# A change to a kernel

A Trainium2 kernel in raw Bass. Each change is traced through the code before it is run; then its result is given, and at the end why.

## The inputs

The reference program's inputs, by name, type and shape:

~~~text
x: float32 [6250, 256]
src: int32 [200000]
dst: int32 [200000]
edge_weight: float32 [200000]
L0_gnn_weight: float32 [256, 256]
L0_gnn_bias: float32 [256]
L0_mix_Wq: float32 [256, 256]
L0_mix_bq: float32 [256]
L0_mix_Wk: float32 [256, 256]
L0_mix_bk: float32 [256]
L0_mix_Wv: float32 [256, 256]
L0_mix_bv: float32 [256]
L0_mix_Wo: float32 [256, 256]
L0_mix_bo: float32 [256]
L0_mix_W1: float32 [256, 1024]
L0_mix_b1: float32 [1024]
L0_mix_W2: float32 [1024, 256]
L0_mix_b2: float32 [256]
L0_mix_ln1_g: float32 [256]
L0_mix_ln1_b: float32 [256]
L0_mix_ln2_g: float32 [256]
L0_mix_ln2_b: float32 [256]
L0_ffn_gamma: float32 [256]
L0_ffn_beta: float32 [256]
L0_ffn_Wr: float32 [256, 8]
L0_ffn_br: float32 [8]
L0_ffn_W1: float32 [8, 256, 512]
L0_ffn_b1: float32 [8, 512]
L0_ffn_W2: float32 [8, 512, 256]
L0_ffn_b2: float32 [8, 256]
~~~

## The kernel

This version passes the check below. Parts that the changes do not touch are left out, as marked.

~~~python
import concourse.bass as bass
from concourse import mybir
from contextlib import ExitStack
F32 = mybir.dt.float32
F32R = mybir.dt.float32r
I32 = mybir.dt.int32
U32 = mybir.dt.uint32
ALU = mybir.AluOpType
ACT = mybir.ActivationFunctionType
ds = bass.ds
P = 128
N = 6250
NE = 200000
D = 256
KC = D // P
NH = 8
DH = D // NH
FF = 1024
FC = FF // P
E = 8
H = 512
HC = H // P
EPS = 1e-5
NB = -(-N // P)
LASTN = N - (NB - 1) * P
GB = 4
FULL = NB // GB
assert NB == FULL * GB + 1
EC = -(-NE // P)
TAILE = NE - (P - 1) * EC
SH = 8
SCAT_STEPS = -(-EC // (2 * SH))
ECP = SCAT_STEPS * 2 * SH
GT = 4
GS = GT * P
NG = (P * EC + GS * NB) // GS
HALF_G = 2
GATHER_STEPS = -(-NG // (2 * HALF_G))
NG = GATHER_STEPS * 2 * HALF_G
NT = NG * GT
HT = HALF_G * GT
CARRY = 2 * HALF_G
ZERO_DMAS = 16
STATB = 7
assert NB % STATB == 0
def wait(eng, sem, value, passed=None):
    eng.wait_ge(sem, value)
def wait_apart(eng, sem, value, passed):
    eng.wait_ge(sem, value)
    eng.sem_inc(passed, 1)
class Chain:
    def __init__(self, eng, sem, passed=None):
        self.eng, self.sem, self.base, self.off, self.k, self.passed = eng, sem, 0, 0, 0, passed
    def __call__(self, ins, apart=False):
        self.k += 1
        ins.then_inc(self.sem, 1)
        (wait_apart if apart else wait)(self.eng, self.sem, self.off + (self.base + self.k), self.passed)
    def turn(self, i, per):
        self.base, self.off, self.k = self.base + self.k, i * per, 0
    def end_turn(self, per):
        assert self.k == per, (self.k, per)
    def after(self, turns, per):
        self.base, self.off, self.k = self.base + turns * per, 0, 0
def over_groups(eng, chain, per, body):
    if chain is not None:
        chain.turn(0, 0)
    with eng.Fori(0, FULL) as g:
        if chain is not None:
            chain.off, chain.k = g * per, 0
        body(g, GB)
        if chain is not None:
            chain.end_turn(per)
    if chain is not None:
        chain.after(FULL, per)
    body(FULL, 1)
LO_CREDIT, GELU_CREDIT, DOWN_CREDIT, READ_CREDIT = 2, 1, 2 * GB, GB
PREPARE_SEQ = 4 + 2 + 3 + 4 + 4
def over_pairs(eng, chain, per, body):
    assert FULL % 2 == 0
    if chain is not None:
        chain.turn(0, 0)
    with eng.Fori(0, FULL // 2 - 1) as i:
        if chain is not None:
            chain.off, chain.k = i * per, 0
        over_pairs.turn = i
        for k in range(2):
            body(i * 2 + k, k, GB, GB)
        if chain is not None:
            chain.end_turn(per)
    if chain is not None:
        chain.after(FULL // 2 - 1, per)
    body(FULL - 2, 0, GB, GB)
    body(FULL - 1, 1, GB, 1)
    body(FULL, 0, 1, 0)
def program(nc, x, src, dst, edge_weight, gnn_w, gnn_b, Wq, bq, Wk, bk, Wv, bv, Wo, bo,
            W1, b1, W2, b2, ln1_g, ln1_b, ln2_g, ln2_b, gamma, beta, Wr, br, eW1, eb1, eW2, eb2, out):
    support = nc.dram_tensor("support", (NB * P, D), F32).ap()
    slots = nc.dram_tensor("slots", (P * NT + (ECP - EC) * P, 4), F32).ap()
    xnb = nc.dram_tensor("xnb", (NB * P, D), F32).ap()
    resid = nc.dram_tensor("resid", (NB * P, D), F32).ap()
    agg = nc.dram_tensor("agg", ((NB + NG) * P, D), F32).ap()
    ctx = ExitStack()
    with ctx:
        def sem(name):
            return ctx.enter_context(nc.semaphore(name))
        def alloc(stack, name, shape, dt=F32):
            return stack.enter_context(nc.sbuf_tensor(name, shape, dt))
        ident = alloc(ctx, "ident", [P, P])
        iota_row = alloc(ctx, "iota_row", [P, P])
        ones = alloc(ctx, "ones", [P, P])
        eps_col = alloc(ctx, "eps_col", [P, 1])
        ps = [ctx.enter_context(nc.psum_tensor(f"ps{i}", [P, 512], F32)) for i in range(8)]
        early = ExitStack()
        R = alloc(early, "R", [P, NB, D])
        mv = alloc(early, "mv", [P, NB, 2])
        rstd = alloc(early, "rstd", [P, NB])
        rec = alloc(early, "rec", [P, ECP, 4])
        pos_i = alloc(early, "pos_i", [P, ECP], I32)
        cnt = alloc(early, "cnt", [P, NB])
        base = alloc(early, "base", [P, NB])
# ... lines 121 to 125 left out
        iota_g = alloc(early, "iota_g", [P, NG])
        keep = alloc(early, "keep", [P, NG])
        dest_f = alloc(early, "dest_f", [P, NG])
        dest_i = alloc(early, "dest_i", [P, NG], I32)
# ... lines 130 to 132 left out
        st_rec = [alloc(early, f"st_rec{h}", [P, SH, 4]) for h in range(2)]
        st_pos = [alloc(early, f"st_pos{h}", [P, SH], I32) for h in range(2)]
        st_tab = [alloc(early, f"st_tab{h}", [P, HT, 4]) for h in range(2)]
        big = alloc(early, "big", [P, 2, HT, D])
        rows = [big[:, h, :, :] for h in range(2)]
        uT = big[:, :, :, :].rearrange("p h t d -> p (h t d)").rearrange("p (f t) -> p f t", f=FC)
        mid = alloc(early, "mid", [P, 2, HT * P])
        hot = [mid[:, h, :].rearrange("p (t n) -> p t n", t=HT) for h in range(2)]
        xn = mid[:, 0, :].rearrange("p (t d) -> p t d", t=GB)
        xnT = mid[:, 1, :].rearrange("p (c t) -> p c t", c=KC)
        carry = alloc(early, "carry", [P, CARRY, D])
        wg_sb = alloc(early, "wg_sb", [P, KC, D])
        wkv_sb = alloc(early, "wkv_sb", [P, KC, 2 * D])
# ... lines 146 to 159 left out
        ksum = alloc(early, "ksum", [P, KC])
        ksel = alloc(early, "ksel", [P, KC, P])
        stats = alloc(early, "stats", [P, STATB, 6])
        smv = alloc(early, "smv", [P, STATB, 2])
        gmv = alloc(early, "gmv", [P, GB, 2])
        grs = alloc(early, "grs", [P, GB])
        edge = ExitStack()
        hi = alloc(edge, "hi", [P, EC])
        ea = alloc(edge, "ea", [P, EC])
        eb = alloc(edge, "eb", [P, EC])
        ec = alloc(edge, "ec", [P, EC])
        gflags = ea[:, 0:3 * NG].rearrange("p (k g) -> p k g", k=3)
        edge.close()
        qneg = alloc(early, "qneg", [P, KC, GB * P])
        qphi = alloc(early, "qphi", [P, KC, GB * P])
        attnT = alloc(early, "attnT", [P, KC, GB * P])
        h1 = alloc(early, "h1", [P, GB, D])
        tmp = alloc(early, "tmp", [P, GB, D])
# ... lines 178 to 211 left out
        consts = sem("consts")
# ... lines 213 to 225 left out
        flags_summed = sem("flags_summed")
        pos_done = sem("pos_done")
        dest_done = sem("dest_done")
# ... lines 229 to 266 left out
        mix_done = sem("mix_done")
        tab_in = [sem(f"tab_in{h}") for h in range(2)]
        gathered = [sem(f"gathered{h}") for h in range(2)]
        hot_done = [sem(f"hot_done{h}") for h in range(2)]
        summed = [sem(f"summed{h}") for h in range(2)]
        carried = sem("carried")
        agg_stored = [sem(f"agg_stored{c}") for c in range(CARRY)]
        xnb_ready = sem("xnb_ready")
        xnb_stored = sem("xnb_stored")
        resid_stored = sem("resid_stored")
        late_in = sem("late_in")
        stage_in = [sem(f"stage_in{k}") for k in range(2)]
        whi_done = sem("whi_done")
# ... lines 280 to 302 left out
        MIXW_DMAS = 18
        LATE_DMAS = 6
        block = ctx.enter_context(nc.Block())
        @block.sync
        def _(sp):
# ... lines 308 to 319 left out
                sp.dma_start(row_b[:, n, :], a.partition_broadcast(P)).then_inc(mixw_in, 16)
            sp.dma_start(bkv_b[:, 0:D], bk.partition_broadcast(P)).then_inc(mixw_in, 16)
            sp.dma_start(bkv_b[:, D:2 * D], bv.partition_broadcast(P)).then_inc(mixw_in, 16)
            with nc.allow_non_contiguous_dma(reason="bias columns, a few kilobytes"):
                sp.dma_start(bq_col[:, :], bq.rearrange("(c p) -> p c", p=P)).then_inc(mixw_in, 16)
                sp.dma_start(b1_col[:, :], b1.rearrange("(c p) -> p c", p=P)).then_inc(mixw_in, 16)
            sp.wait_ge(pos_done, 1)
            def stage(it, h):
                col = it * (2 * SH) + h * SH
                sp.dma_start(st_rec[h][:, :, :], rec[:, ds(col, SH), :]).then_inc(staged[h], 16)
                sp.dma_start(st_pos[h][:, :], pos_i[:, ds(col, SH)]).then_inc(staged[h], 16)
            for h in range(2):
                stage(0, h)
            with sp.Fori(1, SCAT_STEPS) as it:
                for h in range(2):
                    sp.wait_ge(scattered[h], it * (16 * SH))
                    stage(it, h)
            for h in range(2):
                sp.wait_ge(scattered[h], SCAT_STEPS * 16 * SH)
            table = slots[0:P * NT, :].rearrange("(p t) c -> p t c", p=P)
            def load_slots(it, h):
                sp.dma_start(st_tab[h][:, :, :], table[:, ds(it * (2 * HT) + h * HT, HT), :]).then_inc(tab_in[h], 16)
            for h in range(2):
                load_slots(0, h)
            with sp.Fori(1, GATHER_STEPS) as it:
                for h in range(2):
                    sp.wait_ge(gathered[h], it * (16 * HT))
                    sp.wait_ge(hot_done[h], it)
                    load_slots(it, h)
            sp.wait_ge(carried, NG)
            for h in range(2):
                sp.wait_ge(gathered[h], GATHER_STEPS * 16 * HT)
            for c in range(CARRY):
                sp.wait_ge(agg_stored[c], NG // CARRY * 16)
            sp.wait_ge(resid_stored, 16 * (FULL + 1))
            sp.wait_ge(xnb_stored, 16 * (FULL + 1))
            for n, a in enumerate((gamma, beta)):
                sp.dma_start(lrow_b[:, n, :], a.partition_broadcast(P)).then_inc(late_in, 16)
            sp.dma_start(br_b[:, :], br.partition_broadcast(P)).then_inc(late_in, 16)
            sp.dma_start(eb2_sb[:, :], eb2).then_inc(late_in, 16)
# ... lines 360 to 364 left out
                    sp.wait_ge(wlo_done, 2 * (e - 1) + 1)
                sp.dma_start(work[:, 2 * (e % 2), :].rearrange("p (c n) -> p c n", c=KC),
                             eW1[e, :, :].rearrange("(c p) n -> p c n", p=P)).then_inc(stage_in[e % 2], 16)
                sp.dma_start(work[:, 2 * (e % 2) + 1, :].rearrange("p (c n) -> p c n", c=HC),
                             eW2[e, :, :].rearrange("(c p) n -> p c n", p=P)).then_inc(stage_in[e % 2], 16)
            sp.wait_ge(wlo_done, 2 * E + 1)
            def store_group(g, k, nb):
                sp.wait_ge(down_read, g * (E * GB) + (E * nb + READ_CREDIT))
                if nb == GB:
                    sp.dma_start(out[ds(g * (GB * P), GB * P), :].rearrange("(t p) d -> p t d", p=P),
                                 y[k]).then_inc(out_stored[k], 16)
                else:
                    sp.dma_start(out[g * (GB * P):N, :], y[k][0:LASTN, 0, :]).then_inc(out_stored[k], 16)
            def load_group(n, k, nb, before):
                row = n * (GB * P)
                if before:
                    sp.wait_ge(zt_done, n * KC)
                for to, a in ((ag, agg), (xb, xnb)):
                    sp.dma_start(to[:, 0:nb, :], a[ds(row, nb * P), :].rearrange("(t p) d -> p t d", p=P)).then_inc(group_in[k], 16)
                if before == 2:
                    sp.wait_ge(out_stored[k], (n // 2 if isinstance(n, int) else before_pairs[0]) * 16)
                sp.dma_start(y[k][:, 0:nb, :], resid[ds(row, nb * P), :].rearrange("(t p) d -> p t d", p=P)).then_inc(group_in[k], 16)
            before_pairs = [0]
            load_group(0, 0, GB, 0)
# ... lines 389 to 398 left out
            store_group(FULL, 0, 1)
            sp.wait_ge(out_stored[0], 16 * (FULL // 2 + 1))
            sp.wait_ge(out_stored[1], 16 * (FULL // 2))
        @block.gpsimd
        def _(pool):
# ... lines 404 to 410 left out
                                   pattern=[[1, P]], channel_multiplier=-1))
            bv3 = blockones[:, :].rearrange("p (h d) -> p h d", d=DH)
            seq(pool.affine_select(out=bv3, in_=ones[:, :].rearrange("p (h d) -> p h d", d=DH), compare_op=ALU.is_ge,
                                   fill=0.0, base=0, pattern=[[-DH, P // DH], [0, DH]], channel_multiplier=1))
            pool.affine_select(out=bv3, in_=bv3, compare_op=ALU.is_ge, fill=0.0, base=DH - 1,
                               pattern=[[DH, P // DH], [0, DH]], channel_multiplier=-1).then_inc(consts, 1)
            if ECP > EC:
                pool.iota(pos_i[:, EC:ECP], [[P, ECP - EC]], base=P * NT, channel_multiplier=1).then_inc(consts, 1)
            pool.wait_ge(slots_zero, 16 * ZERO_DMAS)
            with pool.Fori(0, SCAT_STEPS) as it:
                for h in range(2):
                    wait_apart(pool, staged[h], it * 32 + 32, pool_passed)
                    for j in range(SH):
                        pool.indirect_dma_start(
                            out=slots, out_offset=bass.IndirectOffsetOnAxis(ap=st_pos[h][:, j:j + 1], axis=0),
                            in_=st_rec[h][:, j, :], in_offset=None).then_inc(scattered[h], 16)
            pool.wait_ge(sup_stored, 16 * (FULL + 1))
            def gather(it, h):
                wait_apart(pool, tab_in[h], it * 16 + 16, pool_passed)
                for j in range(HT):
                    pool.indirect_dma_start(
                        out=rows[h][:, j, :], out_offset=None, in_=support,
                        in_offset=bass.IndirectOffsetOnAxis(ap=st_tab[h][:, j, 0:1].bitcast(I32), axis=0)
                    ).then_inc(gathered[h], 16)
            pool.wait_ge(mix_done, FULL + 1)
            for h in range(2):
                gather(0, h)
            with pool.Fori(1, GATHER_STEPS) as it:
                for h in range(2):
                    pool.wait_ge(summed[h], it * HALF_G)
                    gather(it, h)
        @block.tensor
        def _(pe):
            pe.wait_ge(consts, 1)
            pe.wait_ge(counts_done, 1)
            pe.matmul(ps[6][:, 0:NB], lhsT=tri[:, :], rhs=cnt[:, :], start=True, stop=True)
            pe.matmul(ps[6][:, 64:64 + NB], lhsT=ones[:, :], rhs=cnt[:, :], start=True, stop=True)
            pe.matmul(ps[6][0:NB, 128:129], lhsT=cnt[:, :], rhs=ones[:, 0:1], start=True, stop=True).then_inc(sums_ready, 1)
            pe.wait_ge(gb_done, 1)
            pe.matmul(ps[5][0:NB, 0:1], lhsT=tri[0:NB, 0:NB], rhs=gcol[0:NB, 0:1], start=True, stop=True).then_inc(sg_ready, 1)
            pe.wait_ge(flags_done, 1)
            for k, bank in enumerate((6, 7, 5)):
                last = pe.matmul(ps[bank][:, 0:NG], lhsT=ones[0:NB, :], rhs=gflags[0:NB, k, :], start=True, stop=True)
            last.then_inc(flags_summed, 1)
            pe.wait_ge(dest_done, 1)
            def transposes(nb, source, banks, done):
                for c in range(KC):
                    for j in range(nb):
                        last = pe.transpose(ps[banks[c]][:, j * P:(j + 1) * P], source[:, j, c * P:(c + 1) * P], ident[:, :])
                last.then_inc(done, 1)
# ... lines 461 to 467 left out
                def products(j):
                    if j >= 2:
                        pe.wait_ge(kv_read, g * GB + (j - 1))
                        pe.wait_ge(sup_read, g * GB + (j - 1))
                    for c in range(KC):
                        last = pe.matmul(ps[2 + j % 2][:, :], lhsT=xnT[:, c, j * P:(j + 1) * P], rhs=wkv_sb[:, c, :],
                                         start=(c == 0), stop=(c == KC - 1))
                    last.then_inc(kv_done, 1)
                    for c in range(KC):
                        last = pe.matmul(ps[4 + j % 2 * 2][:, 0:D], lhsT=xnT[:, c, j * P:(j + 1) * P],
                                         rhs=wg_sb[:, c, :], start=(c == 0), stop=(c == KC - 1))
                    last.then_inc(sup_done, 1)
                def accumulate(j):
                    pe.wait_ge(kphi_done, g * GB + (j + 1))
                    for c in range(KC):
                        last = pe.matmul(ps[5][:, c * (P + 4):c * (P + 4) + P + 1], lhsT=kphi[0:rowsn, j % 2, c * P:(c + 1) * P],
                                         rhs=vaug[0:rowsn, j % 2, c, 0:P + 1], start=False, stop=False, skip_group_check=True)
                    last.then_inc(acc_done, 1)
# ... lines 486 to 490 left out
            over_groups(pe, None, 0, pass1)
            pe.matmul(ps[5][:, 0:2 * (P + 4)], lhsT=zeros[:, 0:P], rhs=zeros[:, 0:2 * (P + 4)], start=False, stop=True).then_inc(kvacc_done, 1)
            pe.wait_ge(kvbd_done, 1)
            def pass2(g, nb):
                T = nb * P
# ... lines 496 to 531 left out
            def sum_half(it, h, wait_free):
                pe.wait_ge(hot_done[h], it + 1)
                pe.wait_ge(gathered[h], it * (16 * HT) + 16 * HT)
                for q in range(HALF_G):
                    c = h * HALF_G + q
                    if wait_free:
                        pe.wait_ge(carried, it * CARRY + (c + 1 - CARRY))
                    for t in range(GT):
                        k = q * GT + t
                        last = pe.matmul(ps[c][:, 0:D], lhsT=hot[h][:, k, :], rhs=rows[h][:, k, :],
                                         start=(t == 0), stop=(t == GT - 1))
                    last.then_inc(summed[h], 1)
# ... lines 544 to 549 left out
            def split_product(to, a, b, first=True, last=True):
                for n, (s, m) in enumerate(((0, 0), (0, 1), (1, 0))):
                    ins = pe.matmul(to, lhsT=a(s), rhs=b(m), start=(first and n == 0), stop=(last and n == 2))
                return ins
# ... lines 554 to 586 left out
            def up(g, e, k, nb):
                T = nb * P
                for f in range(HC):
                    c = e * HC + f
                    if f == 0:
                        pe.wait_ge(gelu_done, g * (E * HC) + (c + GELU_CREDIT))
                    if f == 3:
                        pe.wait_ge(gelu_done, g * (E * HC) + (c - 2 + GELU_CREDIT))
                    for kc in range(KC):
                        last = split_product(ps[f % 3][:, 0:T], lambda s: up_w[s][:, e, kc, f * P:(f + 1) * P],
                                             lambda m: z_s[m][:, k, kc, 0:T], kc == 0, kc == KC - 1)
                    last.then_inc(up_done, 1)
            def down(g, e, nb):
                pe.wait_ge(lo_done, g * (E * HC) + (e * HC + HC + LO_CREDIT))
                for j in range(nb):
                    read = (e - 1) * nb + j + 1 if e else j + 1 - GB
                    pe.wait_ge(down_read, g * (E * GB) + (read + READ_CREDIT))
                    for f in range(HC):
                        last = split_product(ps[4 + j][:, 0:D], lambda s: hid_s[s][:, e % 2, f, j * P:(j + 1) * P],
                                             lambda m: down_w[m][:, e, f, :], f == 0, f == HC - 1)
                    last.then_inc(down_done, 1)
            def group(g, k, nb, nb_next):
                for e in range(E):
                    if e + 1 < E:
                        up(g, e + 1, k, nb)
                    elif nb_next:
                        up(g + 1, 0, 1 - k, nb_next)
                    down(g, e, nb)
                    if e == 0:
                        prepare(8, g, k, nb)
                    if nb_next:
                        prepare(e, g + 1, 1 - k, nb_next)
# ... lines 619 to 624 left out
        def _(act):
# ... lines 626 to 632 left out
            def copy_transposed(g, nb, wait, to, done):
                T = nb * P
                act.wait_ge(wait, g + 1)
                act.activation(to[:, 0, 0:T], ps[0][:, 0:T], ACT.Copy)
                act.activation(to[:, 1, 0:T], ps[1][:, 0:T], ACT.Copy).then_inc(done, 1)
            def pass1(g, nb):
                copy_transposed(g, nb, tr_done, xnT, trc_done)
                for j in range(nb):
                    n = g * GB + (j + 1)
                    act.wait_ge(kneg_done, n)
                    act.activation(kneg[:, j % 2, :], kneg[:, j % 2, :], ACT.Exp).then_inc(kexp_done, 1)
                    act.wait_ge(sup_done, n)
                    act.activation(sup_sb[:, j, :], ps[4 + j % 2 * 2][:, 0:D], ACT.Copy).then_inc(sup_read, 1)
                act.wait_ge(sup_read, g * GB + nb)
                act.dma_start(support[ds(g * (GB * P), nb * P), :].rearrange("(t p) d -> p t d", p=P),
                              sup_sb[:, 0:nb, :]).then_inc(sup_stored, 16)
                act.wait_ge(sup_stored, g * 16 + 16)
            over_groups(act, None, 0, pass1)
            def pass2(g, nb):
                T = nb * P
                copy_transposed(g, nb, tr2_done, xnT, trc2_done)
                act.wait_ge(xnb_ready, g + 1)
                act.dma_start(xnb[ds(g * (GB * P), T), :].rearrange("(t p) d -> p t d", p=P), sup_sb[:, 0:nb, :]).then_inc(xnb_stored, 16)
                for hh in range(KC):
                    act.wait_ge(qneg_done, g * KC + (hh + 1))
# ... lines 658 to 666 left out
                act.activation(grs[:, 0:nb], gmv[:, 0:nb, 1], ACT.Sqrt, bias=eps_col[:, 0:1]).then_inc(std2_done, 1)
                act.wait_ge(mix_done, g + 1)
                act.dma_start(resid[ds(g * (GB * P), T), :].rearrange("(t p) d -> p t d", p=P), h1[:, 0:nb, :]).then_inc(resid_stored, 16)
                act.wait_ge(resid_stored, g * 16 + 16)
            over_groups(act, None, 0, pass2)
            act.wait_ge(dest_done, 1)
            with act.Fori(0, GATHER_STEPS) as it:
                for c in range(CARRY):
                    where = act.value_load(dest_i[0:1, ds(it * CARRY + c, 1)], min_val=0, max_val=NB + NG - 1)
                    act.wait_ge(carried, it * CARRY + (c + 1))
                    act.dma_start(agg[ds(where * P, P), :], carry[:, c, :]).then_inc(agg_stored[c], 16)
            act.wait_ge(late_in, 16 * LATE_DMAS)
            act.activation(router_w[0][:, :, :], router_f[:, :, :], ACT.Copy).then_inc(whi_done, 1)
            for e in range(E):
                act.wait_ge(stage_in[e % 2], 32 * (e // 2 + 1))
                for n, w in enumerate((up_w, down_w)):
                    act.activation(w[0][:, e, :, :].rearrange("p c n -> p (c n)"), work[:, 2 * (e % 2) + n, :],
                                   ACT.Copy).then_inc(whi_done, 1)
            def prepare(slot, n, k, nb):
                T = nb * P
# ... lines 687 to 689 left out
                if slot in (2, 3):
                    c = slot - 2
                    act.wait_ge(zt_done, n * KC + (c + 1))
                    act.activation(z_s[0][:, k, c, 0:T], ps[3][:, 0:T], ACT.Copy).then_inc(zhi_done, 1)
                if slot == 5:
                    act.wait_ge(gap_done, n + 1)
                    act.activation(gw[:, 0:nb, 1], gw[:, 0:nb, 0], ACT.Exp).then_inc(exp_done, 1)
                if slot == 6:
                    act.wait_ge(wft_done, n + 1)
                    act.activation(wfT[:, 0:T], ps[3][0:E, 0:T], ACT.Copy).then_inc(wftc_done, 1)
            def hidden(g, e, nb):
                T = nb * P
                for f in range(HC):
# ... lines 703 to 710 left out
                    act.wait_ge(gelu_done, g * (E * HC) + (n + GELU_CREDIT))
                    act.activation(hid_s[0][:, e % 2, f, 0:T], hid[:, f % 2, 0:T], ACT.Copy).then_inc(hi_done, 1)
            def group(g, k, nb, nb_next):
                for e in range(E):
                    if e + 1 < E:
                        hidden(g, e + 1, nb)
                    elif nb_next:
                        hidden(g + 1, 0, nb_next)
                    if nb_next:
                        prepare(e, g + 1, 1 - k, nb_next)
# ... lines 721 to 725 left out
        def _(dve):
# ... lines 727 to 729 left out
            seq(dve.memset(eai[:, TAILE:EC], 0))
            dve.memset(ec[:, TAILE:EC], 0.0).then_inc(e_ready, 1)
            dve.memset(R[:, NB - 1, :], 0.0).then_inc(r_ready, 1)
            dve.memset(zeros[:, :], 0.0).then_inc(z_ready, 1)
            dve.memset(eps_col[:, :], EPS)
            dve.memset(vaug[:, :, :, P:P + 1], 1.0)
            dve.memset(carry[:, CARRY - 1, :], 0.0)
            seq(dve.memset(rec[:, :, :], 0.0))
            dve.wait_ge(edges_in, 16 * 6)
            dve.tensor_copy(out=rec[:, 0:EC, 0].bitcast(I32), in_=eai)
            seq(dve.tensor_copy(out=rec[:, 0:EC, 2], in_=ec[:, :]))
            dve.tensor_scalar(out=eai, in0=ebi, scalar1=7, scalar2=None, op0=ALU.logical_shift_right)
            seq(dve.tensor_scalar(out=eci, in0=ebi, scalar1=127, scalar2=None, op0=ALU.bitwise_and))
            dve.tensor_copy(out=hi[:, :], in_=eai)
            seq(dve.tensor_copy(out=rec[:, 0:EC, 1], in_=eci))
            dve.wait_ge(consts, 1)
            seq.turn(0, 0)
            with dve.Fori(0, NB) as b:
                seq.off, seq.k = b * 1, 0
                seq(dve.tensor_scalar(out=ea[:, :], in0=hi[:, :], scalar1=iota_row[:, ds(b, 1)], scalar2=None,
                                      op0=ALU.is_equal, op1=ALU.add, accum_out=cnt[:, ds(b, 1)]))
            seq.after(NB, 1)
            dve.sem_inc(counts_done, 1)
            dve.wait_ge(sums_ready, 1)
            def groups_of(count, out_f, out_i):
                seq(dve.tensor_scalar(out=out_i, in0=count, scalar1=float(GS - 1), scalar2=None, op0=ALU.add))
                seq(dve.tensor_scalar(out=out_i, in0=out_i, scalar1=GS.bit_length() - 1, scalar2=None, op0=ALU.logical_shift_right))
                seq(dve.tensor_scalar(out=out_f, in0=out_i, scalar1=1.0, scalar2=None, op0=ALU.max))
# ... lines 758 to 767 left out
            seq(dve.tensor_tensor(out=gcol[0:NB, 2:3], in0=gcol[0:NB, 1:2], in1=gcol[0:NB, 0:1], op=ALU.add))
            seq(dve.tensor_scalar(out=gcol[0:NB, 3:4], in0=gcol[0:NB, 2:3], scalar1=-1.0, scalar2=None, op0=ALU.add))
            for k, (col, op) in enumerate(((2, ALU.is_ge), (1, ALU.is_equal), (3, ALU.is_equal))):
                seq(dve.tensor_scalar(out=gflags[0:NB, k, :], in0=iota_g[0:NB, :], scalar1=gcol[0:NB, col:col + 1],
                                      scalar2=None, op0=op))
            dve.sem_inc(flags_done, 1)
            dve.wait_ge(flags_summed, 1)
            seq.turn(0, 0)
            with dve.Fori(0, NB) as b:
                seq.off, seq.k = b * 3, 0
                seq(dve.tensor_scalar(out=ea[:, :], in0=hi[:, :], scalar1=iota_row[:, ds(b, 1)], scalar2=None, op0=ALU.is_equal))
                seq(dve.tensor_tensor_scan(out=ec[:, :], data0=ones[:, 0:1].to_broadcast([P, EC]), data1=ea[:, :],
                                           initial=base[:, ds(b, 1)], op0=ALU.mult, op1=ALU.add), apart=True)
                seq(dve.copy_predicated(eb[:, :], eai, ec[:, :]))
            seq.after(NB, 3)
            seq(dve.tensor_copy(out=eai, in_=eb[:, :]))
            seq(dve.tensor_scalar(out=eci, in0=eai, scalar1=2, scalar2=127, op0=ALU.logical_shift_right, op1=ALU.bitwise_and))
            seq(dve.tensor_scalar(out=eb[:, :], in0=eci, scalar1=float(NT), scalar2=None, op0=ALU.mult))
            seq(dve.tensor_scalar(out=eci, in0=eai, scalar1=9, scalar2=None, op0=ALU.logical_shift_right))
            seq(dve.scalar_tensor_tensor(out=eb[:, :], in0=eci, scalar=float(GT), in1=eb[:, :], op0=ALU.mult, op1=ALU.add))
            seq(dve.tensor_scalar(out=eci, in0=eai, scalar1=3, scalar2=None, op0=ALU.bitwise_and))
            dve.wait_ge(consts, 1 + (ECP > EC))
            dve.tensor_tensor(out=pos_i[:, 0:EC], in0=eci, in1=eb[:, :], op=ALU.add).then_inc(pos_done, 1)
            dve.wait_ge(flags_summed, 1)
            dve.tensor_scalar(out=keep[:, :], in0=ps[7][:, 0:NG], scalar1=-1.0, scalar2=1.0, op0=ALU.mult, op1=ALU.add)
            seq(dve.tensor_scalar(out=iota_g[:, :], in0=iota_g[:, :], scalar1=float(NB), scalar2=None, op0=ALU.add))
            seq(dve.tensor_tensor(out=dest_f[:, :], in0=ps[6][:, 0:NG], in1=iota_g[:, :], op=ALU.subtract))
            seq(dve.tensor_tensor(out=dest_f[:, :], in0=dest_f[:, :], in1=ps[5][:, 0:NG], op=ALU.mult))
            dve.tensor_tensor(out=dest_i[:, :], in0=dest_f[:, :], in1=iota_g[:, :], op=ALU.add).then_inc(dest_done, 1)
            dve.wait_ge(x_in, 32)
            seq.turn(0, 0)
            with dve.Fori(0, NB // STATB) as t:
                seq.off, seq.k = t * 3, 0
                for j in range(STATB):
                    last = dve.bn_stats(out=stats[:, j, :], in_=R[:, ds(t * STATB + j, 1), :].rearrange("p a d -> p (a d)"))
# ... lines 803 to 811 left out
            def normalise(g, nb, to, source, dynamic):
                for j in range(nb):
                    n = g * GB + j
                    s = source[:, ds(n, 1), :].rearrange("p a d -> p (a d)") if dynamic else source[:, j, :]
                    last = dve.tensor_scalar(out=to[:, j, :], in0=s, scalar1=mv[:, ds(n, 1), 0:1].rearrange("p a d -> p (a d)"),
                                             scalar2=rstd[:, ds(n, 1)], op0=ALU.subtract, op1=ALU.mult)
                return last
            dve.wait_ge(mixw_in, 16 * MIXW_DMAS)
            def pass1(g, nb):
                normalise(g, nb, xn, R, True).then_inc(xn_done, 1)
                for j in range(nb):
                    n = g * GB + (j + 1)
# ... lines 824 to 844 left out
            def wide(row, nb):
                return row_b[:, row:row + 1, :].to_broadcast([P, nb, D])
# ... lines 847 to 868 left out
            def pass2(g, nb):
                T = nb * P
                normalise(g, nb, xn, R, True).then_inc(xn2_done, 1)
                dve.wait_ge(xn2_done, g + 1)
                dve.tensor_tensor(out=sup_sb[:, 0:nb, :], in0=xn[:, 0:nb, :], in1=wide(6, nb), op=ALU.add).then_inc(xnb_ready, 1)
# ... lines 874 to 911 left out
                seq(layer_norm(nb, tmp, (row_b[:, 4, :], row_b[:, 5, :]), lambda j: tmp[:, j, :], var2_done, std2_done, g))
                dve.tensor_tensor(out=h1[:, 0:nb, :], in0=tmp[:, 0:nb, :], in1=R[:, ds(g * GB, nb), :], op=ALU.add).then_inc(mix_done, 1)
            PASS2_SEQ = 14
            dve.wait_ge(sup_stored, 16 * (FULL + 1))
            over_groups(dve, seq, PASS2_SEQ, pass2)
            dve.wait_ge(mix_done, FULL + 1)
            def select(it, h, wait_free):
                dve.wait_ge(tab_in[h], it * 16 + 16)
                if wait_free:
                    dve.wait_ge(summed[h], it * HALF_G)
                for k in range(HT):
                    last = dve.tensor_scalar(out=hot[h][:, k, :], in0=iota_row[:, :], scalar1=st_tab[h][:, k, 1:2],
                                             scalar2=st_tab[h][:, k, 2:3], op0=ALU.is_equal, op1=ALU.mult)
                last.then_inc(hot_done[h], 1)
            def carry_on(it, h, wait_stored):
                for q in range(HALF_G):
                    c = h * HALF_G + q
                    dve.wait_ge(summed[h], it * HALF_G + (q + 1))
                    if wait_stored:
                        dve.wait_ge(agg_stored[c], it * 16)
                    dve.scalar_tensor_tensor(out=carry[:, c, :], in0=carry[:, (c - 1) % CARRY, :],
                                             scalar=keep[:, ds(it * CARRY + c, 1)], in1=ps[c][:, 0:D],
                                             op0=ALU.mult, op1=ALU.add).then_inc(carried, 1)
                    dve.wait_ge(carried, it * CARRY + (c + 1))
            def step(it, stored_before, stored):
                select(it, 0, True)
                carry_on(it - 1, 1, stored_before)
                select(it, 1, True)
                carry_on(it, 0, stored)
            select(0, 0, False)
            select(0, 1, False)
            carry_on(0, 0, False)
            step(1, False, True)
            with dve.Fori(2, GATHER_STEPS) as it:
                step(it, True, True)
# ... lines 947 to 952 left out
            dve.tensor_tensor(out=router_w[1][:, :, :], in0=router_f[:, :, :], in1=router_w[0][:, :, :].bitcast(F32),
                              op=ALU.subtract).then_inc(wlo_done, 1)
            for e in range(E):
                for n, w in enumerate((up_w, down_w)):
                    dve.wait_ge(whi_done, 2 * e + n + 2)
                    dve.tensor_tensor(out=w[1][:, e, :, :].rearrange("p c n -> p (c n)"), in0=work[:, 2 * (e % 2) + n, :],
                                      in1=w[0][:, e, :, :].rearrange("p c n -> p (c n)").bitcast(F32),
                                      op=ALU.subtract).then_inc(wlo_done, 1)
            def prepare(slot, n, k, nb, pair):
                T = nb * P
                if slot == 0:
# ... lines 964 to 973 left out
                    dve.tensor_scalar(out=lrs[:, 0:nb], in0=lmv[:, 0:nb, 1], scalar1=1.0 + EPS, scalar2=EPS * EPS,
                                      op0=ALU.mult, op1=ALU.add).then_inc(var_t, 1)
                if slot == 1:
                    dve.wait_ge(std_t, n + 1)
# ... lines 978 to 986 left out
                if slot in (2, 3):
                    c = slot - 2
                    dve.wait_ge(zhi_done, n * KC + (c + 1))
                    dve.tensor_tensor(out=z_s[1][:, k, c, 0:T], in0=ps[3][:, 0:T], in1=z_s[0][:, k, c, 0:T].bitcast(F32),
                                      op=ALU.subtract).then_inc(zlo_done, 1)
                if slot == 4:
                    dve.wait_ge(logit_done, n + 1)
# ... lines 994 to 1000 left out
                    seq(last)
                    dve.tensor_tensor(out=gw[:, 0:nb, 0], in0=top[:, 0:nb, 1], in1=top[:, 0:nb, 0], op=ALU.subtract).then_inc(gap_done, 1)
                if slot == 5:
                    seq(dve.tensor_copy(out=topf[:, 0:nb, :], in_=topi[:, 0:nb, 0:2]))
# ... lines 1005 to 1024 left out
            def low_parts(g, e, nb):
                for f in range(HC):
                    dve.wait_ge(hi_done, g * (E * HC) + (e * HC + f + 1))
                    dve.tensor_tensor(out=hid_s[1][:, e % 2, f, 0:nb * P], in0=hid[:, f % 2, 0:nb * P],
                                      in1=hid_s[0][:, e % 2, f, 0:nb * P].bitcast(F32), op=ALU.subtract).then_inc(lo_done, 1)
            def add_expert(g, e, k, nb):
                for j in range(nb):
                    n = e * nb + j + 1
                    dve.wait_ge(down_done, g * (E * GB) + (n + DOWN_CREDIT))
                    if e:
                        dve.wait_ge(down_read, g * (E * GB) + (n - nb + READ_CREDIT))
                    dve.scalar_tensor_tensor(out=y[k][:, j, :], in0=ps[4 + j][:, 0:D], scalar=wfull[k][:, j, e:e + 1],
                                             in1=y[k][:, j, :], op0=ALU.mult, op1=ALU.add).then_inc(down_read, 1)
# ... lines 1038 to 1054 left out
_OUT = ("out", (N, D))
_NAMES = ["x", "src", "dst", "edge_weight", "L0_gnn_weight", "L0_gnn_bias", "L0_mix_Wq", "L0_mix_bq", "L0_mix_Wk",
# ... lines 1057 to 1059 left out
def kernel(**inputs):
# ... lines 1061 to 1065 left out
    for name in _NAMES:
        a = np.ascontiguousarray(inputs[name])
        arrays["in_" + name] = a
        args.append(nc.dram_tensor("in_" + name, a.shape, mybir.dt.from_np(a.dtype), kind="ExternalInput").ap())
    out = nc.dram_tensor(_OUT[0], _OUT[1], F32, kind="ExternalOutput").ap()
# ... lines 1071 to 1074 left out
~~~

## The check

Each version is built for the chip and then run in the instruction-level simulator with its race detector on. The run must end, and the outputs must be finite and agree with the reference within bounds. A version can fail by a data race, a semaphore race, a deadlock, NaN or inf, wrong values, a read of memory that it has not written, or a refusal by the build. The simulator fills memory that was never written with NaN and refuses most reads of bytes that still belong to an earlier tile.

## Change 1, to the kernel above

~~~diff
--- before.py
+++ after.py
@@ -31,15 +31,20 @@
 SH = 8
 SCAT_STEPS = -(-EC // (2 * SH))
 ECP = SCAT_STEPS * 2 * SH
-GT = 4
+PARTS = 7
+PART_STEPS = SCAT_STEPS // PARTS
+PC = ECP // PARTS
+assert SCAT_STEPS == PARTS * PART_STEPS and ECP - PC < EC
+GT = 2
 GS = GT * P
 NG = (P * EC + GS * NB) // GS
-HALF_G = 2
+HALF_G = 4
 GATHER_STEPS = -(-NG // (2 * HALF_G))
 NG = GATHER_STEPS * 2 * HALF_G
 NT = NG * GT
 HT = HALF_G * GT
 CARRY = 2 * HALF_G
+assert NG % 2 == 0 and NG // 2 <= 512
 ZERO_DMAS = 16
 STATB = 7
 assert NB % STATB == 0
@@ -98,7 +103,7 @@
     slots = nc.dram_tensor("slots", (P * NT + (ECP - EC) * P, 4), F32).ap()
     xnb = nc.dram_tensor("xnb", (NB * P, D), F32).ap()
     resid = nc.dram_tensor("resid", (NB * P, D), F32).ap()
-    agg = nc.dram_tensor("agg", ((NB + NG) * P, D), F32).ap()
+    agg = nc.dram_tensor("agg", (NB * P, D), F32).ap()
     ctx = ExitStack()
     with ctx:
         def sem(name):
@@ -111,7 +116,7 @@
         eps_col = alloc(ctx, "eps_col", [P, 1])
         ps = [ctx.enter_context(nc.psum_tensor(f"ps{i}", [P, 512], F32)) for i in range(8)]
         early = ExitStack()
-        R = alloc(early, "R", [P, NB, D])
+        R = alloc(early, "R", [P, NB + 1, D])
         mv = alloc(early, "mv", [P, NB, 2])
         rstd = alloc(early, "rstd", [P, NB])
         rec = alloc(early, "rec", [P, ECP, 4])
@@ -136,6 +141,7 @@
         big = alloc(early, "big", [P, 2, HT, D])
         rows = [big[:, h, :, :] for h in range(2)]
         uT = big[:, :, :, :].rearrange("p h t d -> p (h t d)").rearrange("p (f t) -> p f t", f=FC)
+        gflags = big[:, :, :, :].rearrange("p h t d -> p (h t d)")[:, 0:3 * NG].rearrange("p (k g) -> p k g", k=3)
         mid = alloc(early, "mid", [P, 2, HT * P])
         hot = [mid[:, h, :].rearrange("p (t n) -> p t n", t=HT) for h in range(2)]
         xn = mid[:, 0, :].rearrange("p (t d) -> p t d", t=GB)
@@ -163,12 +169,12 @@
         smv = alloc(early, "smv", [P, STATB, 2])
         gmv = alloc(early, "gmv", [P, GB, 2])
         grs = alloc(early, "grs", [P, GB])
+        pads = alloc(early, "pads", [P, ECP - EC], I32)
         edge = ExitStack()
-        hi = alloc(edge, "hi", [P, EC])
+        hi = alloc(edge, "hi", [P, ECP])
         ea = alloc(edge, "ea", [P, EC])
         eb = alloc(edge, "eb", [P, EC])
         ec = alloc(edge, "ec", [P, EC])
-        gflags = ea[:, 0:3 * NG].rearrange("p (k g) -> p k g", k=3)
         edge.close()
         qneg = alloc(early, "qneg", [P, KC, GB * P])
         qphi = alloc(early, "qphi", [P, KC, GB * P])
@@ -270,7 +276,8 @@
         hot_done = [sem(f"hot_done{h}") for h in range(2)]
         summed = [sem(f"summed{h}") for h in range(2)]
         carried = sem("carried")
-        agg_stored = [sem(f"agg_stored{c}") for c in range(CARRY)]
+        sum_kept = sem("sum_kept")
+        agg_stored = [sem(f"agg_stored{k}") for k in range(2)]
         xnb_ready = sem("xnb_ready")
         xnb_stored = sem("xnb_stored")
         resid_stored = sem("resid_stored")
@@ -323,17 +330,26 @@
             with nc.allow_non_contiguous_dma(reason="bias columns, a few kilobytes"):
                 sp.dma_start(bq_col[:, :], bq.rearrange("(c p) -> p c", p=P)).then_inc(mixw_in, 16)
                 sp.dma_start(b1_col[:, :], b1.rearrange("(c p) -> p c", p=P)).then_inc(mixw_in, 16)
-            sp.wait_ge(pos_done, 1)
             def stage(it, h):
                 col = it * (2 * SH) + h * SH
                 sp.dma_start(st_rec[h][:, :, :], rec[:, ds(col, SH), :]).then_inc(staged[h], 16)
                 sp.dma_start(st_pos[h][:, :], pos_i[:, ds(col, SH)]).then_inc(staged[h], 16)
-            for h in range(2):
-                stage(0, h)
-            with sp.Fori(1, SCAT_STEPS) as it:
+            def restage(it):
                 for h in range(2):
                     sp.wait_ge(scattered[h], it * (16 * SH))
                     stage(it, h)
+            sp.wait_ge(pos_done, 1)
+            for h in range(2):
+                stage(0, h)
+            with sp.Fori(1, PART_STEPS) as it:
+                restage(it)
+            with sp.Fori(1, PARTS - 1) as part:
+                with sp.Fori(0, PART_STEPS) as it:
+                    sp.wait_ge(pos_done, part + 1)
+                    restage(part * PART_STEPS + it)
+            sp.wait_ge(pos_done, PARTS + 1)
+            with sp.Fori(SCAT_STEPS - PART_STEPS, SCAT_STEPS) as it:
+                restage(it)
             for h in range(2):
                 sp.wait_ge(scattered[h], SCAT_STEPS * 16 * SH)
             table = slots[0:P * NT, :].rearrange("(p t) c -> p t c", p=P)
@@ -349,8 +365,10 @@
             sp.wait_ge(carried, NG)
             for h in range(2):
                 sp.wait_ge(gathered[h], GATHER_STEPS * 16 * HT)
-            for c in range(CARRY):
-                sp.wait_ge(agg_stored[c], NG // CARRY * 16)
+            sp.wait_ge(sum_kept, NG)
+            FIRST = 2 * GB
+            for k, (lo, hi_) in enumerate(((0, FIRST), (FIRST, NB))):
+                sp.dma_start(agg[lo * P:hi_ * P, :].rearrange("(t p) d -> p t d", p=P), R[:, lo:hi_, :]).then_inc(agg_stored[k], 16)
             sp.wait_ge(resid_stored, 16 * (FULL + 1))
             sp.wait_ge(xnb_stored, 16 * (FULL + 1))
             for n, a in enumerate((gamma, beta)):
@@ -368,6 +386,8 @@
                 sp.dma_start(work[:, 2 * (e % 2) + 1, :].rearrange("p (c n) -> p c n", c=HC),
                              eW2[e, :, :].rearrange("(c p) n -> p c n", p=P)).then_inc(stage_in[e % 2], 16)
             sp.wait_ge(wlo_done, 2 * E + 1)
+            for k in range(2):
+                sp.wait_ge(agg_stored[k], 16)
             def store_group(g, k, nb):
                 sp.wait_ge(down_read, g * (E * GB) + (E * nb + READ_CREDIT))
                 if nb == GB:
@@ -414,8 +434,7 @@
                                    fill=0.0, base=0, pattern=[[-DH, P // DH], [0, DH]], channel_multiplier=1))
             pool.affine_select(out=bv3, in_=bv3, compare_op=ALU.is_ge, fill=0.0, base=DH - 1,
                                pattern=[[DH, P // DH], [0, DH]], channel_multiplier=-1).then_inc(consts, 1)
-            if ECP > EC:
-                pool.iota(pos_i[:, EC:ECP], [[P, ECP - EC]], base=P * NT, channel_multiplier=1).then_inc(consts, 1)
+            pool.iota(pads[:, :], [[P, ECP - EC]], base=P * NT, channel_multiplier=1).then_inc(consts, 1)
             pool.wait_ge(slots_zero, 16 * ZERO_DMAS)
             with pool.Fori(0, SCAT_STEPS) as it:
                 for h in range(2):
@@ -449,8 +468,10 @@
             pe.wait_ge(gb_done, 1)
             pe.matmul(ps[5][0:NB, 0:1], lhsT=tri[0:NB, 0:NB], rhs=gcol[0:NB, 0:1], start=True, stop=True).then_inc(sg_ready, 1)
             pe.wait_ge(flags_done, 1)
-            for k, bank in enumerate((6, 7, 5)):
-                last = pe.matmul(ps[bank][:, 0:NG], lhsT=ones[0:NB, :], rhs=gflags[0:NB, k, :], start=True, stop=True)
+            for k in range(3):
+                for half in range(2):
+                    last = pe.matmul(ps[2 * k + half][:, 0:NG // 2], lhsT=ones[0:NB, :],
+                                     rhs=gflags[0:NB, k, half * (NG // 2):(half + 1) * (NG // 2)], start=True, stop=True)
             last.then_inc(flags_summed, 1)
             pe.wait_ge(dest_done, 1)
             def transposes(nb, source, banks, done):
@@ -670,11 +691,13 @@
                 act.wait_ge(resid_stored, g * 16 + 16)
             over_groups(act, None, 0, pass2)
             act.wait_ge(dest_done, 1)
+            act.wait_ge(mix_done, FULL + 1)
             with act.Fori(0, GATHER_STEPS) as it:
                 for c in range(CARRY):
-                    where = act.value_load(dest_i[0:1, ds(it * CARRY + c, 1)], min_val=0, max_val=NB + NG - 1)
+                    where = act.value_load(dest_i[0:1, ds(it * CARRY + c, 1)], min_val=0, max_val=NB)
                     act.wait_ge(carried, it * CARRY + (c + 1))
-                    act.dma_start(agg[ds(where * P, P), :], carry[:, c, :]).then_inc(agg_stored[c], 16)
+                    act.activation(R[:, ds(where, 1), :].rearrange("p a d -> p (a d)"), carry[:, c, :],
+                                   ACT.Copy).then_inc(sum_kept, 1)
             act.wait_ge(late_in, 16 * LATE_DMAS)
             act.activation(router_w[0][:, :, :], router_f[:, :, :], ACT.Copy).then_inc(whi_done, 1)
             for e in range(E):
@@ -734,19 +757,20 @@
             dve.memset(eps_col[:, :], EPS)
             dve.memset(vaug[:, :, :, P:P + 1], 1.0)
             dve.memset(carry[:, CARRY - 1, :], 0.0)
+            dve.memset(hi[:, EC:ECP], 0.0)
             seq(dve.memset(rec[:, :, :], 0.0))
             dve.wait_ge(edges_in, 16 * 6)
             dve.tensor_copy(out=rec[:, 0:EC, 0].bitcast(I32), in_=eai)
             seq(dve.tensor_copy(out=rec[:, 0:EC, 2], in_=ec[:, :]))
             dve.tensor_scalar(out=eai, in0=ebi, scalar1=7, scalar2=None, op0=ALU.logical_shift_right)
             seq(dve.tensor_scalar(out=eci, in0=ebi, scalar1=127, scalar2=None, op0=ALU.bitwise_and))
-            dve.tensor_copy(out=hi[:, :], in_=eai)
+            dve.tensor_copy(out=hi[:, 0:EC], in_=eai)
             seq(dve.tensor_copy(out=rec[:, 0:EC, 1], in_=eci))
             dve.wait_ge(consts, 1)
             seq.turn(0, 0)
             with dve.Fori(0, NB) as b:
                 seq.off, seq.k = b * 1, 0
-                seq(dve.tensor_scalar(out=ea[:, :], in0=hi[:, :], scalar1=iota_row[:, ds(b, 1)], scalar2=None,
+                seq(dve.tensor_scalar(out=ea[:, :], in0=hi[:, 0:EC], scalar1=iota_row[:, ds(b, 1)], scalar2=None,
                                       op0=ALU.is_equal, op1=ALU.add, accum_out=cnt[:, ds(b, 1)]))
             seq.after(NB, 1)
             dve.sem_inc(counts_done, 1)
@@ -771,29 +795,41 @@
                 seq(dve.tensor_scalar(out=gflags[0:NB, k, :], in0=iota_g[0:NB, :], scalar1=gcol[0:NB, col:col + 1],
                                       scalar2=None, op0=op))
             dve.sem_inc(flags_done, 1)
+            mask, count, slot = ea[:, 0:PC], ec[:, 0:PC], eb[:, 0:PC]
+            mask_i, slot_i, low_i = eai[:, 0:PC], eai[:, 0:PC], eci[:, 0:PC]
+            SHIFT = GT.bit_length() - 1
+            PART_SEQ = NB * 4 + 6
+            seq.turn(0, 0)
+            dve.wait_ge(consts, 2)
+            with dve.Fori(0, PARTS) as part:
+                with dve.Fori(0, NB) as b:
+                    seq.off, seq.k = part * PART_SEQ + b * 4, 0
+                    seq(dve.tensor_scalar(out=mask, in0=hi[:, ds(part * PC, PC)], scalar1=iota_row[:, ds(b, 1)],
+                                          scalar2=None, op0=ALU.is_equal))
+                    seq(dve.tensor_tensor_scan(out=count, data0=ones[:, 0:1].to_broadcast([P, PC]), data1=mask,
+                                               initial=base[:, ds(b, 1)], op0=ALU.mult, op1=ALU.add), apart=True)
+                    seq(dve.copy_predicated(slot, mask_i, count))
+                    seq(dve.tensor_scalar(out=base[:, ds(b, 1)], in0=count[:, PC - 1:PC], scalar1=0.0, scalar2=None, op0=ALU.add))
+                seq.off, seq.k = part * PART_SEQ + NB * 4, 0
+                seq(dve.tensor_copy(out=slot_i, in_=slot))
+                seq(dve.tensor_scalar(out=low_i, in0=slot_i, scalar1=SHIFT, scalar2=P - 1, op0=ALU.logical_shift_right,
+                                      op1=ALU.bitwise_and))
+                seq(dve.tensor_scalar(out=slot, in0=low_i, scalar1=float(NT), scalar2=None, op0=ALU.mult))
+                seq(dve.tensor_scalar(out=low_i, in0=slot_i, scalar1=GS.bit_length() - 1, scalar2=None,
+                                      op0=ALU.logical_shift_right))
+                seq(dve.scalar_tensor_tensor(out=slot, in0=low_i, scalar=float(GT), in1=slot, op0=ALU.mult, op1=ALU.add))
+                seq(dve.tensor_scalar(out=low_i, in0=slot_i, scalar1=GT - 1, scalar2=None, op0=ALU.bitwise_and))
+                dve.tensor_tensor(out=pos_i[:, ds(part * PC, PC)], in0=low_i, in1=slot, op=ALU.add).then_inc(pos_done, 1)
+            seq.after(PARTS, PART_SEQ)
+            dve.tensor_copy(out=pos_i[:, EC:ECP], in_=pads[:, :]).then_inc(pos_done, 1)
             dve.wait_ge(flags_summed, 1)
-            seq.turn(0, 0)
-            with dve.Fori(0, NB) as b:
-                seq.off, seq.k = b * 3, 0
-                seq(dve.tensor_scalar(out=ea[:, :], in0=hi[:, :], scalar1=iota_row[:, ds(b, 1)], scalar2=None, op0=ALU.is_equal))
-                seq(dve.tensor_tensor_scan(out=ec[:, :], data0=ones[:, 0:1].to_broadcast([P, EC]), data1=ea[:, :],
-                                           initial=base[:, ds(b, 1)], op0=ALU.mult, op1=ALU.add), apart=True)
-                seq(dve.copy_predicated(eb[:, :], eai, ec[:, :]))
-            seq.after(NB, 3)
-            seq(dve.tensor_copy(out=eai, in_=eb[:, :]))
-            seq(dve.tensor_scalar(out=eci, in0=eai, scalar1=2, scalar2=127, op0=ALU.logical_shift_right, op1=ALU.bitwise_and))
-            seq(dve.tensor_scalar(out=eb[:, :], in0=eci, scalar1=float(NT), scalar2=None, op0=ALU.mult))
-            seq(dve.tensor_scalar(out=eci, in0=eai, scalar1=9, scalar2=None, op0=ALU.logical_shift_right))
-            seq(dve.scalar_tensor_tensor(out=eb[:, :], in0=eci, scalar=float(GT), in1=eb[:, :], op0=ALU.mult, op1=ALU.add))
-            seq(dve.tensor_scalar(out=eci, in0=eai, scalar1=3, scalar2=None, op0=ALU.bitwise_and))
-            dve.wait_ge(consts, 1 + (ECP > EC))
-            dve.tensor_tensor(out=pos_i[:, 0:EC], in0=eci, in1=eb[:, :], op=ALU.add).then_inc(pos_done, 1)
-            dve.wait_ge(flags_summed, 1)
-            dve.tensor_scalar(out=keep[:, :], in0=ps[7][:, 0:NG], scalar1=-1.0, scalar2=1.0, op0=ALU.mult, op1=ALU.add)
-            seq(dve.tensor_scalar(out=iota_g[:, :], in0=iota_g[:, :], scalar1=float(NB), scalar2=None, op0=ALU.add))
-            seq(dve.tensor_tensor(out=dest_f[:, :], in0=ps[6][:, 0:NG], in1=iota_g[:, :], op=ALU.subtract))
-            seq(dve.tensor_tensor(out=dest_f[:, :], in0=dest_f[:, :], in1=ps[5][:, 0:NG], op=ALU.mult))
-            dve.tensor_tensor(out=dest_i[:, :], in0=dest_f[:, :], in1=iota_g[:, :], op=ALU.add).then_inc(dest_done, 1)
+            for half in range(2):
+                cols = slice(half * (NG // 2), (half + 1) * (NG // 2))
+                bucket, is_first, is_last = [ps[2 * k + half][:, 0:NG // 2] for k in (0, 1, 2)]
+                dve.tensor_scalar(out=keep[:, cols], in0=is_first, scalar1=-1.0, scalar2=1.0, op0=ALU.mult, op1=ALU.add)
+                seq(dve.tensor_scalar(out=dest_f[:, cols], in0=bucket, scalar1=-float(NB), scalar2=None, op0=ALU.add))
+                seq(dve.tensor_tensor(out=dest_f[:, cols], in0=dest_f[:, cols], in1=is_last, op=ALU.mult))
+            dve.tensor_scalar(out=dest_i[:, :], in0=dest_f[:, :], scalar1=float(NB), scalar2=None, op0=ALU.add).then_inc(dest_done, 1)
             dve.wait_ge(x_in, 32)
             seq.turn(0, 0)
             with dve.Fori(0, NB // STATB) as t:
@@ -923,21 +959,21 @@
                     last = dve.tensor_scalar(out=hot[h][:, k, :], in0=iota_row[:, :], scalar1=st_tab[h][:, k, 1:2],
                                              scalar2=st_tab[h][:, k, 2:3], op0=ALU.is_equal, op1=ALU.mult)
                 last.then_inc(hot_done[h], 1)
-            def carry_on(it, h, wait_stored):
+            def carry_on(it, h, wait_kept):
                 for q in range(HALF_G):
                     c = h * HALF_G + q
                     dve.wait_ge(summed[h], it * HALF_G + (q + 1))
-                    if wait_stored:
-                        dve.wait_ge(agg_stored[c], it * 16)
+                    if wait_kept:
+                        dve.wait_ge(sum_kept, it * CARRY + (c + 1 - CARRY))
                     dve.scalar_tensor_tensor(out=carry[:, c, :], in0=carry[:, (c - 1) % CARRY, :],
                                              scalar=keep[:, ds(it * CARRY + c, 1)], in1=ps[c][:, 0:D],
                                              op0=ALU.mult, op1=ALU.add).then_inc(carried, 1)
                     dve.wait_ge(carried, it * CARRY + (c + 1))
-            def step(it, stored_before, stored):
+            def step(it, kept_before, kept):
                 select(it, 0, True)
-                carry_on(it - 1, 1, stored_before)
+                carry_on(it - 1, 1, kept_before)
                 select(it, 1, True)
-                carry_on(it, 0, stored)
+                carry_on(it, 0, kept)
             select(0, 0, False)
             select(0, 1, False)
             carry_on(0, 0, False)
~~~

### Trace

1. Hunks, in order.
   - Constants: `GT` 2, `HALF_G` 4, hence `CARRY` 8; `PARTS` 7.
   - `agg` shrinks to `NB * P` rows. `R` gains a block.
   - `gflags` moves from `ea` to `big`. New `pads`; `hi` widens to `ECP`.
   - Semaphores: `sum_kept` is new, `agg_stored` becomes two.
   - sync: staging by parts; two DMAs from `R` to `agg`; the `agg_stored` waits move down.
   - gpsimd: iota into `pads`. tensor: flag sums in banks 0 to 5.
   - scalar: group sums copied into `R[:, where]`.
   - vector: pad memset, positions by part, `dest_f` by halves, `carry_on` waits on `sum_kept`.

2. Constants. EC = 1563, SCAT_STEPS = 98, ECP = 1568, PC = 224, PART_STEPS = 14. The asserts give 98 = 7*14 and 1344 < 1563. NB = 49, GS = 256. (200064 + 12544)//256 = 830, GATHER_STEPS = 104, NG = 832, NT = 1664. HT stays 8, so `big`, `mid` and `st_tab` keep their sizes. `NG // 2` is 416 fp32, inside one 512-column bank.

3. Space. `R` adds 1024 bytes, four NG-wide tiles 4*392*4 = 6272, `carry` 4096, `pads` and `hi` 20 each. Growth is about 11 KiB. Several allocation lines are left out, so the total cannot be formed.

4. Is `gflags` in `big` safe? It takes 2496 of 4096 words. Its writer is the vector loop before `flags_done`, on partitions 0:49; the PE reads after that. Gathers into `big` wait `mix_done`. `uT` belongs to pass2, and the PE passes `dest_done` before its transposes. Unread source lines for `slots_zero` remain; nothing printed points them at `big`.

5. Position loop. Each bucket does mask, scan, predicated copy and base update: 4 chained increments. 49*4 = 196, then six chained operations, 202 = `PART_SEQ`. Part 0, b 0 starts at base+1; part 3, b 10 at 606+40+1; part 6's tail at 1212+196+1 to 1414. `seq.after` adds 1414. The counts agree.

6. Does a bucket's count survive a part boundary? `base[b]` takes `count[:, PC - 1:PC]`, after the scan's completion was waited for. The next part's scan starts from it. Part 6 covers 1344 to 1567; the five pad columns hold hi = 0 by the new memset and follow the real columns, so bucket 0 overcounts only there. Their positions are overwritten from `pads`. Every `hi` is a bucket number, so `slot` is fully written.

7. Decode: t = slot & 1, partition = (slot >> 1) & 127, group = slot >> 8, position = partition*1664 + group*2 + t. This matches the table view. The largest value, about 213 thousand, is exact below 2^24.

8. Staging. First part: `pos_done` 1, it 0..13. Part 1: wait 2, steps 14..27. Part 5: wait 6, steps 70..83. The last waits 8 (seven parts plus the pad copy), steps 84..97. `restage` waits `it * 128` on `scattered`; at it = 97 that is 12416, final 12544. The DMA reads only finished columns.

9. The pad copy overwrites columns 1563:1568 of the preceding vector instruction without a wait. It reads none of that output. The Trainium skill's VectorE page places a drain before the next operation and warns only about a read after a write; its PSUM page calls the vector queue strict FIFO. Write order therefore holds. `consts` reaching 2 covers `pads`.

10. Flag sums. k 0 uses banks 0,1; k 1 banks 2,3; k 2 banks 4,5. The reader takes `ps[2 * k + half]` in the same order. The last matmul carries `flags_summed`, and matmuls complete in program order. Nothing else touches those banks until `dest_done`. (bucket - 49)*last + 49 gives the bucket for a last group and 49 otherwise. Trailing groups give 49, legal in the 50-block `R`. `iota_g` is unmodified now and has no later printed reader.

11. Gather banks: c is 0..7. PE at it = 1, c = 0 waits carried 1; c = 7 waits 8. `carry_on(0, 1)` precedes `select(1, 1)`, so the second half at it = 1 can proceed. At it = 103, c = 7 it waits 824. No cycle with ACT: `sum_kept` at it = 1, c = 0 needs 1, and ACT needs only carried 1 for it. Iteration 0 overwrites pass2 banks only after `hot_done`, which follows `mix_done` 13.

12. ACT writes into `R` after `mix_done` 13, so pass2's reads are over. `carried` covers each source; `sum_kept` covers reuse of a carry slot. Successive writes to block 49 come from one FIFO engine and nobody reads it. Every bucket has at least one group by `ALU.max` 1, so blocks 0..48 are all replaced. SBUF activation copies are legal, and 49 is the register bound.

13. `agg` stores: 8 blocks then 41, after `sum_kept` 832. Both `agg_stored` waits precede every `load_group`, so the DRAM read is ordered; the last reads rows 6144:6272, inside 6272.

14. Can late loads overwrite `R` while those DMAs read it? The old order waited for all stores first. Now `lrow_b`, `work` and the ACT/DVE weight tiles are written before `agg_stored` is waited for; `resid_stored` and `xnb_stored` do not cover the new reads. A race could follow if any such tile shares bytes with `R`. `up_w` and `down_w` take 4*32768 = 131072 bytes and `work` 16384. With about 208 KiB usable, taking off 51200 leaves about 161,600, so a layout clear of `R` is possible, with the `z_s` and `hid_s` tiles over it. The placement lines (178 to 211) are left out; this stays open.

15. Weighing. Counts, banks, indices and carry protocol close. The riskiest new access is the DMA read of `R` beside early late-phase writes. Its DRAM side is closed by `sp.wait_ge(agg_stored[k], 16)`; its SBUF side stays open here, and a data race is possible. The forecast is a narrow pass.

Verdict before the run: it passes the check (chance of passing: 57 in 100).

### Result

The version failed with a data race.

~~~text
RaceCondition: Single-core race (core 0)
WRITE(pos_i) without proper synchronization with prior op WRITE(pos_i) which is DVE instruction #1502, but this WRITE is only synchronized with DVE instructions through #1501.
Prior Instruction I-5754 : DVE TensorTensor out=[dt.int32@pos_i_set:R[DVE_tmp_5759][[1568, 128], [1, 224]]] in=[dt.int32@ec_set:[[1563, 128], [1, 224]], dt.float32@eb_set:[[1563, 128], [1, 224]]] op=AluOpType.add  update:S[pos_done]++1
Current Instruction I-5763 : DVE TensorCopy out=[dt.int32@pos_i_set+1563:[[1568, 128], [1, 5]]] in=[dt.int32@pads_set:[[5, 128], [1, 5]]]  update:S[pos_done]++1
~~~

## Trying a fix

The message names two vector writes. I-5754, DVE #1502, is a part's closing `tensor_tensor` into 224 columns of `pos_i`; I-5763 is the pad copy into the 5 columns at offset 1563, inside part 6's 1344:1568. The closing write bypasses `seq` and only increments `pos_done`, and the copy follows unwaited, so it is ordered through #1501 only. Step 9 wrongly took queue order for completion. The added pad copy set this off; it must stay last, because part 6 writes those columns. It needs a wait for `pos_done` at `PARTS`. The change repeats the slip on ACT: every non-last group has `where` 49, so successive copies overwrite `R` block 49, while `carried` never waits for the preceding copy. Each copy needs its `sum_kept` completion awaited.

~~~diff
--- before.py
+++ after.py
@@ -699,4 +699,5 @@
                     act.activation(R[:, ds(where, 1), :].rearrange("p a d -> p (a d)"), carry[:, c, :],
                                    ACT.Copy).then_inc(sum_kept, 1)
+                    act.wait_ge(sum_kept, it * CARRY + (c + 1))
             act.wait_ge(late_in, 16 * LATE_DMAS)
             act.activation(router_w[0][:, :, :], router_f[:, :, :], ACT.Copy).then_inc(whi_done, 1)
@@ -822,4 +823,5 @@
                 dve.tensor_tensor(out=pos_i[:, ds(part * PC, PC)], in0=low_i, in1=slot, op=ALU.add).then_inc(pos_done, 1)
             seq.after(PARTS, PART_SEQ)
+            dve.wait_ge(pos_done, PARTS)
             dve.tensor_copy(out=pos_i[:, EC:ECP], in_=pads[:, :]).then_inc(pos_done, 1)
             dve.wait_ge(flags_summed, 1)
~~~

Seven part increments satisfy the new vector wait, and the pad copy then makes the eighth, which the sync engine awaits. Each ACT wait needs only the copy just issued, from 1 up to 832, so neither wait can deadlock, and no counts or space change. What may still surface was hidden by the early stop: late tiles written while the two DMAs read `R`, whose placement is in left-out lines. That keeps the chance moderate. Chance of passing: 72 in 100.

The patched version passed the check.

The pass confirms the `pos_done` wait: with both lines in, no race, deadlock or wrong value remained; the patched version was not run on a chip. The ACT wait was not tested alone, so its need is not proven. It also orders copies into different blocks of `R`, which share no bytes and do not need it. All parts of the change stay.

## Why change 1 failed

The message shows the rule for these two vector writes: a write to bytes written before needs a wait or an explicit drain that reaches the first write, even on one engine. Its "through #1501" counts the vector instructions in order, and the waits stopped one short of #1502. Before the change, `pool.iota` wrote the pad columns and the vector write ended at `EC`. Whether a chip would be harmed is unclear: the Trainium skill's VectorE page has the next operation start after the pipe empties unless it is not held, calls that no visibility fence, and measured failures only of reads after writes.

The trace in hindsight. Step 9 went wrong. It found the exact pair and closed it with "Write order therefore holds", taking strict FIFO and the drain as completion order between two writes. The VectorE page calls the drain a start-to-start gap, "not a data-visibility fence", so it could not close the step. The printed code showed the gap: other dependent vector operations have a wait between them, either through `seq` or on another semaphore, as with `dve.wait_ge(carried, ...)`.

Step 12 reasoned the same way for block 49: "one FIFO engine and nobody reads it". The two DMAs stop at `NB`, so block 49 is indeed unread, but the writes still overlap without a wait; no run shows whether the check would have stopped there.

Step 11's "`carry_on(0, 1)` precedes `select(1, 1)`" is correct. Step 14's open question about `R` did not fail: the patched version keeps that order of stores and late loads. Step 15 therefore named the wrong access as the riskiest and rested its forecast of a pass on the closure in step 9.

To carry over. When a change gives one engine other than the PE two writes that share bytes, such as a padded tail written after a full-width block, look for a wait or an explicit drain between them that reaches the first write, for example the wait on its own semaphore, or on the completion of a later compute instruction of the same engine. For such writes, queue order alone does not satisfy this checker.
